# A change to a kernel

A Trainium2 kernel in Tile for eight cores. Each change is traced through the code before it is run; then its result is given, and at the end why.

## The inputs

From the reference program:

~~~python
kernel_name = 'mk_adaln_d1_jaxref_r8_e971c3'
~~~

The reference program's inputs, by name, type and shape, before any split over the cores:

~~~text
L0_attn_x: bfloat16 [1, 2048, 256]
L0_attn_w_qa: bfloat16 [256, 96]
L0_attn_q_a_norm_w: bfloat16 [96]
L0_attn_w_qb: bfloat16 [96, 3072]
L0_attn_w_kva: bfloat16 [256, 128]
L0_attn_kv_a_norm_w: bfloat16 [64]
L0_attn_w_kvb: bfloat16 [64, 4096]
L0_attn_w_o: bfloat16 [2048, 256]
L0_ffn_w_gate: bfloat16 [256, 8]
L0_ffn_wi_0: bfloat16 [8, 256, 128]
L0_ffn_wi_1: bfloat16 [8, 256, 128]
L0_ffn_wo: bfloat16 [8, 128, 256]
L0_c: bfloat16 [1, 256]
L0_wmod: bfloat16 [256, 1536]
~~~

## The kernel

This version passes the check below.

~~~python
import numpy as np
import ml_dtypes
import concourse.bass as bass
from concourse import mybir
BF = mybir.dt.bfloat16
F32 = mybir.dt.float32
ALU = mybir.AluOpType
ACTF = mybir.ActivationFunctionType
GROUPS = [list(range(8))]
S, D, H, NB = 2048, 256, 16, 16
QL, KL, DN, DR = 96, 64, 128, 64
SCALE = 1.0 / np.sqrt(192.0)
def input_shard_spec():
    ax = ("core_a", "core_b", "hbm")
    return {
        "L0_attn_w_qb": (None, ax),
        "L0_attn_w_kvb": (None, ax),
        "L0_attn_w_o": (ax, None),
    }
def _tables():
    inv = (1.0 / (10000.0 ** (np.arange(0, DR, 2, dtype=np.float32) / DR))).astype(np.float32)
    fr = np.outer(np.arange(S, dtype=np.float32), inv)
    emb = np.concatenate((fr, fr), -1)
    cos, sin = np.cos(emb), np.sin(emb)
    tok = np.concatenate((cos, sin), -1).reshape(2, 8, 8, 16, 128)
    tok = tok.transpose(2, 1, 3, 0, 4).reshape(8, 128, 2, 128)
    tra = np.stack((cos.T, sin.T), 1)
    con = np.zeros((128, 10, 128), np.float32)
    con[:, 0] = np.eye(128)
    con[:, 1] = np.triu(np.ones((128, 128)))
    for e in range(8):
        con[e, 2 + e, :] = 1.0
    b = ml_dtypes.bfloat16
    return tok.astype(b), tra.astype(b), con.astype(b)
def kernel(tc, ins, outs):
    nc = tc.nc
    out = outs[0][0]
    x = ins["L0_attn_x"][0]
    tok_np, tra_np, con_np = _tables()
    tok_d = nc.inline_tensor(tok_np, name="tok_tab")
    tra_d = nc.inline_tensor(tra_np, name="tra_tab")
    con_d = nc.inline_tensor(con_np, name="con_tab")
    with tc.sbuf_pool(name="w", bufs=1) as wp, tc.sbuf_pool(name="a", bufs=2) as ap_, \
            tc.psum_pool(name="ps", bufs=1) as pp:
        def wt(shape, dt=BF, name=None):
            return wp.tile(shape, dt, name=name)
        def mm_ps(shape, dt=F32):
            return pp.tile(shape, dt, name="mm", tag="mm", bufs=2)
        pid = nc.sync.partition_id()
        xv = x.rearrange("(b r p) d -> r b p d", r=8, p=16)
        idt = wt([128, 2, 128], name="idt")
        esel = wt([128, 8, 128], name="esel")
        xt = [wt([128, D], name=f"xt{j}") for j in range(2)]
        xo = [None, wt([64, D], name="xo2"), wt([64, D], name="xo3")]
        cs = wt([128, 2, 128], name="cs")
        cT = wt([128, 2], name="cT")
        wmA = wt([128, 2, 512], name="wmA")
        wmB = wt([128, 2, 1024], name="wmB")
        wcat = wt([128, 2, 288], name="wcat")
        wqb = wt([QL, 384], name="wqb")
        wkvb = wt([KL, 512], name="wkvb")
        wo_a = wt([128, 2, 256], name="wo_a")
        wqn_b = wt([QL, 1], name="wqn_b")
        wkn_b = wt([KL, 1], name="wkn_b")
        wqn = wt([QL, 1], F32, name="wqn")
        wkn = wt([128, 1], F32, name="wkn")
        tra = [wt([128, 2, 1024], name=f"tra{j}") for j in range(2)]
        wg = wt([128, 2, 8], name="wg")
        wi0 = [wt([128, 8, 128], name=f"wi0{k}") for k in range(2)]
        wi1 = [wt([128, 8, 128], name=f"wi1{k}") for k in range(2)]
        wo = wt([128, 8, 256], name="wo")
        wm = ins["L0_wmod"][:, :].rearrange("(k p) n -> p k n", p=128)
        nc.scalar.dma_start(out=cT[:], in_=ins["L0_c"][0].rearrange("(k p) -> p k", p=128))
        nc.scalar.dma_start(out=wmA[:], in_=wm[:, :, 0:512])
        nc.sync.dma_start(out=xt[0][:], in_=xv[bass.ds(pid, 1), 0:8])
        nc.sync.dma_start(out=idt[:], in_=con_d[:, 0:2, :])
        nc.sync.dma_start(out=wcat[:, :, 96:224], in_=ins["L0_attn_w_kva"][:, :].rearrange("(k p) n -> p k n", p=128))
        nc.sync.dma_start(out=wcat[:, :, 0:96], in_=ins["L0_attn_w_qa"][:, :].rearrange("(k p) n -> p k n", p=128))
        nc.sync.dma_start(out=cs[:], in_=tok_d[bass.ds(pid, 1)].rearrange("o p j d -> (o p) j d"))
        nc.sync.dma_start(out=xt[1][:], in_=xv[bass.ds(pid, 1), 8:16])
        nc.gpsimd.dma_start(out=wqn_b[:], in_=ins["L0_attn_q_a_norm_w"][:].rearrange("(p o) -> p o", o=1))
        nc.gpsimd.dma_start(out=wkn_b[:], in_=ins["L0_attn_kv_a_norm_w"][:].rearrange("(p o) -> p o", o=1))
        nc.sync.dma_start(out=wqb[:], in_=ins["L0_attn_w_qb"][:, :])
        nc.sync.dma_start(out=wkvb[:], in_=ins["L0_attn_w_kvb"][:, :])
        nc.sync.dma_start(out=tra[0][64:128], in_=tra_d[:, :, 0:1024])
        def after(dma, dep):
            tc.add_manual_dep(dma.ins, dep.ins.name,
                              mybir.DependencyInfo(mybir.DependencyClass.Sync, mybir.DependencyReason.DATA),
                              reason="bulk load after the gather's operands")
        def bulk1(dep):
            after(nc.sync.dma_start(out=wo_a[:], in_=ins["L0_attn_w_o"][:, :].rearrange("(h p) n -> p h n", p=128)), dep)
            after(nc.sync.dma_start(out=wmB[:], in_=wm[:, :, 512:1536]), dep)
        def bulk2(dep):
            after(nc.sync.dma_start(out=tra[1][64:128], in_=tra_d[:, :, 1024:2048]), dep)
            after(nc.sync.dma_start(out=wg[:], in_=ins["L0_ffn_w_gate"][:, :].rearrange("(k p) n -> p k n", p=128)), dep)
            after(nc.sync.dma_start(out=esel[:], in_=con_d[:, 2:10, :]), dep)
            for i in range(1, 3):
                after(nc.sync.dma_start(out=xo[i][:], in_=xv[bass.ds(pid, 1), 4 * i + 4:4 * i + 8]), dep)
            for k in range(2):
                after(nc.sync.dma_start(out=wi0[k][:], in_=ins["L0_ffn_wi_0"][:, 128 * k:128 * k + 128, :].rearrange("e p m -> p e m")), dep)
                after(nc.sync.dma_start(out=wi1[k][:], in_=ins["L0_ffn_wi_1"][:, 128 * k:128 * k + 128, :].rearrange("e p m -> p e m")), dep)
            after(nc.sync.dma_start(out=wo[:], in_=ins["L0_ffn_wo"][:, :, :].rearrange("e p n -> p e n")), dep)
        ident = idt[:, 0]
        tri = idt[:, 1]
        nhalf = wt([128, 4], F32, name="nhalf")
        nc.gpsimd.memset(nhalf[:], -0.5)
        th = wt([128, 2], F32, name="th")
        nc.scalar.activation(out=th[:], in_=cT[:], func=ACTF.Tanh, scale=0.5)
        sc2 = wt([128, 2], F32, name="sc2")
        nc.vector.scalar_tensor_tensor(out=sc2[:], in0=th[:], scalar=1.0, in1=cT[:], op0=ALU.add, op1=ALU.mult)
        sc = wt([128, 2], name="sc")
        nc.vector.tensor_scalar(out=sc[:], in0=sc2[:], scalar1=0.5, scalar2=None, op0=ALU.mult)
        mod = wt([128, 8], F32, name="mod")
        def modcols(wm_, col0, dst):
            ps = mm_ps([128, 4])
            for m in range(4):
                for k in range(2):
                    nc.tensor.matmul(ps[:, m:m + 1], wm_[:, k, col0 + 128 * m:col0 + 128 * m + 128], sc[:, k:k + 1],
                                     start=(k == 0), stop=(k == 1))
            nc.vector.tensor_copy(out=mod[:, dst:dst + 2], in_=ps[:, 0:2])
            nc.vector.tensor_scalar(out=mod[:, dst + 2:dst + 4], in0=ps[:, 2:4], scalar1=1.0, scalar2=None, op0=ALU.add)
        modcols(wmA, 0, 0)
        def rot_cols(dst, src, n):
            d = dst.rearrange("p k (i two) -> p k i two", two=2)
            s = src.rearrange("p k (i two) -> p k i two", two=2)
            nc.gpsimd.tensor_scalar(out=d[:, :, :, 0], in0=s[:, :, :, 1], scalar1=-1.0, scalar2=0.0, op0=ALU.mult, op1=ALU.add)
            nc.gpsimd.tensor_copy(out=d[:, :, :, 1], in_=s[:, :, :, 0])
        rot_cols(wcat[:, :, 224:288], wcat[:, :, 160:224], 64)
        def ln_stats(src, n, tag):
            st = ap_.tile([n, 6], F32, name="st" + tag)
            nc.vector.bn_stats(out=st[:], in_=src)
            mv = ap_.tile([n, 2], F32, name="mv" + tag)
            nc.vector.bn_aggr(out=mv[:], in_=st[:])
            ve = ap_.tile([n, 1], F32, name="ve" + tag)
            nc.vector.tensor_scalar(out=ve[:], in0=mv[:, 1:2], scalar1=1e-5, scalar2=None, op0=ALU.add)
            rs = ap_.tile([n, 1], F32, name="rs" + tag)
            nc.gpsimd.tensor_tensor(out=rs[:], in0=ve[:], in1=nhalf[0:n, 0:1], op=ALU.pow)
            return mv, rs
        def ln_apply(src, stats, mi, n, ps, tag):
            mv, rs = stats
            xn = ap_.tile([n, 256], BF, name="xn" + tag)
            nc.vector.tensor_scalar(out=xn[:], in0=src, scalar1=mv[:, 0:1], scalar2=rs[:], op0=ALU.subtract, op1=ALU.mult)
            hT = ap_.tile([128, 2, n], BF, name="hT" + tag)
            for k in range(2):
                nc.tensor.transpose(ps[:, k], xn[:, 128 * k:128 * k + 128], ident[0:n, 0:n])
            nc.vector.tensor_scalar(out=hT[:, 0], in0=ps[:, 0], scalar1=mod[:, mi + 2:mi + 3],
                                    scalar2=mod[:, mi:mi + 1], op0=ALU.mult, op1=ALU.add)
            nc.scalar.activation(out=hT[:, 1], in_=ps[:, 1], func=ACTF.Identity, scale=mod[:, mi + 3:mi + 4],
                                 bias=mod[:, mi + 1:mi + 2])
            return hT
        kq = [wt([128, 8, 256], name=f"kq{j}") for j in range(2)]
        va = [wt([128, 8, 72], name=f"va{j}") for j in range(2)]
        wvo_all = wt([128, 8, 256], name="wvo_all")
        nc.vector.memset(wkn[:], 1.0)
        nc.vector.tensor_copy(out=wkn[0:64], in_=wkn_b[:])
        nc.vector.tensor_copy(out=wqn[:], in_=wqn_b[:])
        mine = [wt([128, 256], name=f"mine{j}") for j in range(2)]
        kt = [wt([128, 128], name=f"kt{j}") for j in range(2)]
        kT = [wt([128, 4, 8, 16], name=f"kT{i}") for i in range(4)]
        wq = wt([96, 2, 128], name="wq")
        wr = wt([96, 2, 128], name="wr")
        def big(shape, dt=F32):
            return pp.tile(shape, dt, name="s", tag="s", bufs=2)
        def p1_a(j):
            return ln_stats(xt[j][:], 128, "p")
        def p1_b(j, stats):
            return ln_apply(xt[j][:], stats, 0, 128, mm_ps([128, 2, 128], BF), "p")
        def p1_c(j, hT):
            y = big([128, 288])
            for k in range(2):
                nc.tensor.matmul(y[:], hT[:, k], wcat[:, k], start=(k == 0), stop=(k == 1))
            ss = ap_.tile([128, 2], F32, name="ss")
            junk = ap_.tile([128, 96], F32, name="junk")
            nc.scalar.activation(out=junk[:], in_=y[:, 0:96], func=ACTF.Square, scale=float(96 ** -0.5), accum_out=ss[:, 0:1])
            nc.scalar.activation(out=junk[:, 0:64], in_=y[:, 96:160], func=ACTF.Square, scale=0.125, accum_out=ss[:, 1:2])
            kr = ap_.tile([128, 128], F32, name="kr")
            nc.vector.tensor_tensor(out=kr[:], in0=y[:, 160:288], in1=cs[:, j], op=ALU.mult)
            nc.vector.tensor_tensor(out=kt[j][:, 64:128], in0=kr[:, 0:64], in1=kr[:, 64:128], op=ALU.add)
            nc.vector.tensor_scalar(out=ss[:], in0=ss[:], scalar1=1e-6, scalar2=None, op0=ALU.add)
            rr = ap_.tile([128, 2], F32, name="rr")
            nc.gpsimd.tensor_tensor(out=rr[:], in0=ss[:], in1=nhalf[:, 0:2], op=ALU.pow)
            return y, rr
        def p1_d(j, y, rr):
            qn = ap_.tile([128, 96], BF, name="qn")
            nc.vector.tensor_scalar(out=kt[j][:, 0:64], in0=y[:, 96:160], scalar1=rr[:, 1:2], scalar2=None, op0=ALU.mult)
            nc.vector.tensor_scalar(out=qn[:], in0=y[:, 0:96], scalar1=rr[:, 0:1], scalar2=None, op0=ALU.mult)
            return qn
        def p1_e(j, qn):
            ps = big([128, 2, 128], BF)
            nc.tensor.transpose(ps[:, 0], kt[j][:], ident)
            nc.tensor.transpose(ps[0:96, 1], qn[:], ident)
            nc.vector.tensor_scalar(out=mine[j][:, 0:128], in0=ps[:, 0], scalar1=wkn[:], scalar2=None, op0=ALU.mult)
            return nc.scalar.activation(out=mine[j][0:96, 128:256], in_=ps[0:96, 1], func=ACTF.Copy, scale=wqn[:])
        def gather(j):
            with tc.collective(replica_groups=GROUPS, shared_outs=[kq[j][:], va[j][:]], sems=2) as cc:
                s0, s1 = cc.sems
                i0 = cc.remote_dma_broadcast_einops(kq[j][:], mine[j][:], remote_sem=s0, repeat="R p f -> S p R f")
                i1 = cc.remote_dma_broadcast_einops(va[j][:, :, 0:64], kt[j][:, 0:64], remote_sem=s1,
                                                    repeat="R (b p) l -> S (R p) b l", sizes=dict(p=16))
                cc.wait_inc(s0, i0, acquire=[kq[j][:]])
                cc.wait_inc(s1, i1, acquire=[va[j][:]])
        def kview(i):
            j, c = divmod(i, 2)
            return kq[j][:, :, 0:128].rearrange("q r (b p) -> q b r p", p=16)[:, 4 * c:4 * c + 4]
        def absorb_T():
            ps = mm_ps([128, 4, 128], BF)
            for h in range(2):
                nc.tensor.transpose(ps[:, h, 0:96], wqb[:, 192 * h:192 * h + 128], idt[0:96, 0, 0:96])
                nc.tensor.transpose(ps[:, 2 + h, 0:64], wkvb[:, 256 * h:256 * h + 128], idt[0:64, 0, 0:64])
                nc.tensor.transpose(ps[:, 2 + h, 64:128], wkvb[:, 256 * h + 128:256 * h + 256], idt[0:64, 0, 0:64])
            wT = wt([128, 4, 128], name="wT")
            nc.scalar.copy(out=wT[:, 0:2, 0:96], in_=ps[:, 0:2, 0:96])
            nc.scalar.copy(out=wT[:, 2:4], in_=ps[:, 2:4])
            return wT
        def absorb_mm():
            ps = mm_ps([128, 2, 64])
            for h in range(2):
                nc.tensor.matmul(ps[0:96, h], wT[:, h, 0:96], wT[:, 2 + h, 0:64], start=True, stop=True)
            nc.scalar.copy(out=wq[:, :, 0:64], in_=ps[0:96])
        wog = wt([128, 8, 256], name="wog")
        ga = wt([128, 256], F32, name="ga")
        gb = wt([128, 256], F32, name="gb")
        def late_weights():
            scb = wt([128, 2, 128], name="scb")
            for k in range(2):
                nc.vector.tensor_copy(out=scb[:, k], in_=sc[:, k:k + 1].broadcast_to([128, 128]))
            modcols(wmB, 256, 4)
            yield
            for col0, g, nm in ((0, ga, "ga"), (768, gb, "gb")):
                ps = mm_ps([128, 256])
                for k in range(2):
                    nc.tensor.matmul(ps[:], scb[:, k], wmB[:, k, col0:col0 + 256], start=(k == 0), stop=(k == 1))
                mg = wt([128, 256], F32, name=nm + "m")
                sg = wt([128, 256], F32, name=nm + "s")
                nc.vector.tensor_scalar(out=sg[:], in0=ps[:], scalar1=0.0, scalar2=2.0, op0=ALU.is_ge, op1=ALU.mult)
                nc.vector.tensor_scalar(out=sg[:], in0=sg[:], scalar1=-1.0, scalar2=None, op0=ALU.add)
                nc.vector.tensor_tensor(out=mg[:], in0=ps[:], in1=sg[:], op=ALU.mult)
                nc.vector.scalar_tensor_tensor(out=g[:], in0=mg[:], scalar=0.25, in1=sg[:], op0=ALU.max, op1=ALU.mult)
                yield
            ps = mm_ps([128, 256])
            for h in range(2):
                nc.tensor.matmul(ps[64 * h:64 * h + 64], wT[:, 2 + h, 64:128], wo_a[:, h], start=True, stop=True)
            wkn2 = wt([128, 1], F32, name="wkn2")
            wvo = wt([128, 256], name="wvo")
            nc.vector.tensor_copy(out=wkn2[0:64], in_=wkn_b[:])
            nc.vector.tensor_copy(out=wkn2[64:128], in_=wkn_b[:])
            nc.vector.scalar_tensor_tensor(out=wvo[:], in0=ps[:], scalar=wkn2[:], in1=ga[:], op0=ALU.mult, op1=ALU.mult)
            with tc.collective(replica_groups=GROUPS, shared_outs=[wvo_all[:]], sems=1) as cc:
                inc = cc.remote_dma_broadcast_einops(wvo_all[:], wvo[:], remote_sem=cc.sems[0], repeat="R p f -> S p R f")
                cc.wait_inc(cc.sems[0], inc, acquire=[wvo_all[:]])
            yield
            yield
            for e in range(8):
                nc.gpsimd.tensor_tensor(out=wog[:, e], in0=wo[:, e], in1=gb[:], op=ALU.mult)
        o_in = [wt([128, 8, 128], name="oin0"), wt([64, 8, 128], name="oin2"), wt([64, 8, 128], name="oin3")]
        qts = {}
        def qproj(i):
            j, c = divmod(i, 2)
            qa = kq[j][0:96, :, 128:256].rearrange("q r (b p) -> q b r p", p=16)[:, 4 * c:4 * c + 4]
            qt = ap_.tile([128, 2, 512], BF, name="qt")
            qts[i] = qt
            for h in range(2):
                p1 = mm_ps([128, 512])
                nc.tensor.matmul(p1[:], wq[:, h], qa, start=True, stop=True)
                p2 = mm_ps([128, 512])
                nc.tensor.matmul(p2[:], wr[:, h], qa, start=True, stop=True)
                nc.vector.tensor_tensor(out=qt[:, h], in0=p1[:], in1=tra[j][:, 0, 512 * c:512 * c + 512], op=ALU.mult)
                t2 = ap_.tile([128, 512], BF, name="t2")
                nc.vector.tensor_tensor(out=t2[64:128], in0=p2[64:128], in1=tra[j][64:128, 1, 512 * c:512 * c + 512], op=ALU.mult)
                nc.vector.tensor_tensor(out=qt[64:128, h], in0=qt[64:128, h], in1=t2[64:128], op=ALU.add)
                yield
        def attn(i):
            nkb = 4 * i + 4
            qt = qts[i]
            o = [pp.tile([128, 4, 65], F32, name=f"o{h}") for h in range(2)]
            ps_ = {}
            def av(kb):
                j, b = divmod(kb, 8)
                p = ps_.pop(kb)
                for h in range(2):
                    for sb in range(max(0, kb - 4 * i), 4):
                        nc.tensor.matmul(o[h][:, sb], p[:, h, 128 * sb:128 * sb + 128], va[j][:, b, 0:65],
                                         start=(kb == 0 and sb == 0), stop=(kb == 4 * i + sb), skip_group_check=True)
            for kb in range(nkb):
                q0 = 128 * max(0, kb - 4 * i)
                s = big([128, 2, 512])
                kTb = kT[kb // 4][:, kb % 4].rearrange("q r p -> q (r p)")
                for h in range(2):
                    nc.tensor.matmul(s[:, h, q0:512], kTb, qt[:, h, q0:512], start=True, stop=True)
                p = ap_.tile([128, 2, 512], BF, name="p", bufs=5)
                ps_[kb] = p
                nc.scalar.activation(out=p[:, :, q0:512], in_=s[:, :, q0:512], func=ACTF.Exp, scale=float(SCALE))
                if kb >= 4 * i:
                    for h in range(2):
                        nc.vector.tensor_tensor(out=p[:, h, q0:q0 + 128], in0=p[:, h, q0:q0 + 128], in1=tri, op=ALU.mult)
                yield
                if kb >= 2:
                    av(kb - 2)
            av(nkb - 2)
            av(nkb - 1)
            on = ap_.tile([128, 4, 128], BF, name="on")
            for h in range(2):
                rc = ap_.tile([128, 4, 1], F32, name="rc")
                nc.vector.reciprocal(out=rc[:], in_=o[h][:, :, 64:65])
                nc.vector.tensor_tensor(out=on[:, :, 64 * h:64 * h + 64], in0=o[h][:, :, 0:64],
                                        in1=rc[:].broadcast_to([128, 4, 64]), op=ALU.mult)
            dst = (o_in[0][0:64], o_in[0][64:128], o_in[1][:], o_in[2][:])[i]
            with tc.collective(replica_groups=GROUPS, shared_outs=[dst], sems=1) as cc:
                inc = cc.remote_dma_broadcast_einops(dst, on[:], remote_sem=cc.sems[0],
                                                     rearrange="R (S p) b l -> S (b p) R l", sizes=dict(p=16))
                cc.wait_inc(cc.sems[0], inc, acquire=[dst])
        def owner(w):
            n = (128, 64, 64)[w]
            nb = n // 16
            xs = xt[0] if w == 0 else xo[w]
            tag = f"o{w}"
            def psb(shape, dt=F32):
                return mm_ps(shape, dt) if w < 2 else big(shape, dt)
            oT = ap_.tile([128, 8, n], BF, name="oT" + tag, bufs=1)
            for g in range(2):
                ps = psb([128, 4, n], BF)
                for r in range(4):
                    nc.tensor.transpose(ps[:, r], o_in[w][:, 4 * g + r], ident[0:n, 0:n])
                if g == 0 or w < 2:
                    nc.vector.tensor_copy(out=oT[:, 4 * g:4 * g + 4], in_=ps[:])
                else:
                    nc.scalar.copy(out=oT[:, 4 * g:4 * g + 4], in_=ps[:])
            yield
            ps = psb([n, 256])
            for r in range(8):
                nc.tensor.matmul(ps[:], oT[:, r], wvo_all[:, r], start=(r == 0), stop=(r == 7))
            x1 = ap_.tile([n, 256], F32, name="x1" + tag, bufs=1)
            nc.vector.tensor_tensor(out=x1[:], in0=ps[:], in1=xs[:], op=ALU.add)
            stats = ln_stats(x1[:], n, tag)
            yield
            yield
            hT = ln_apply(x1[:], stats, 4, n, psb([128, 2, n], BF), tag)
            yield
            yield
            lg = psb([n, 8])
            for k in range(2):
                nc.tensor.matmul(lg[:], hT[:, k], wg[:, k], start=(k == 0), stop=(k == 1))
            ls = ap_.tile([n, 8], F32, name="ls" + tag)
            nc.vector.tensor_copy(out=ls[:], in_=lg[:])
            m8 = ap_.tile([n, 8], F32, name="m8" + tag)
            nc.vector.max(out=m8[:], in_=ls[:])
            ex = ap_.tile([n, 8], F32, name="ex" + tag)
            nc.vector.tensor_scalar(out=ex[:], in0=ls[:], scalar1=m8[:, 0:1], scalar2=None, op0=ALU.subtract)
            ee = ap_.tile([n, 8], F32, name="ee" + tag)
            nc.scalar.activation(out=ee[:], in_=ex[:], func=ACTF.Exp)
            aa, gT = [], None
            for g in range(2):
                h0 = psb([128, 4, n])
                h1 = psb([128, 4, n])
                for hh, ww in ((h0, wi0), (h1, wi1)):
                    for e in range(4):
                        for k in range(2):
                            nc.tensor.matmul(hh[:, e], ww[k][:, 4 * g + e], hT[:, k], start=(k == 0), stop=(k == 1))
                tt = ap_.tile([128, 4, n], BF, name="tt" + tag)
                nc.scalar.activation(out=tt[:], in_=h0[:], func=ACTF.Tanh, scale=0.5)
                aa_ = ap_.tile([128, 4, n], BF, name="aa" + tag)
                nc.vector.scalar_tensor_tensor(out=aa_[:], in0=tt[:], scalar=1.0, in1=h0[:], op0=ALU.add, op1=ALU.mult)
                bb_ = ap_.tile([128, 4, n], BF, name="bb" + tag)
                nc.vector.tensor_tensor(out=bb_[:], in0=aa_[:], in1=h1[:], op=ALU.mult)
                aa.append(bb_)
                if g == 0:
                    gg = ap_.tile([n, 8], F32, name="gg" + tag)
                    gs = ap_.tile([n, 1], F32, name="gs" + tag)
                    nc.vector.scalar_tensor_tensor(out=gg[:], in0=ls[:], scalar=m8[:, 1:2], in1=ee[:], op0=ALU.is_ge, op1=ALU.mult, accum_out=gs[:])
                    nc.vector.reciprocal(out=gs[:], in_=gs[:])
                    gn = ap_.tile([n, 8], BF, name="gn" + tag)
                    nc.vector.tensor_scalar(out=gn[:], in0=gg[:], scalar1=gs[:], scalar2=0.5, op0=ALU.mult, op1=ALU.mult)
                yield
                if n == 128:
                    yield
            gT = ap_.tile([8, n], BF, name="gT" + tag)
            ps = psb([8, n], BF)
            nc.tensor.transpose(ps[:], gn[:], ident[0:n, 0:n])
            nc.vector.tensor_copy(out=gT[:], in_=ps[:])
            yield
            it = ap_.tile([128, 8, n], BF, name="it" + tag, bufs=1)
            for g in range(2):
                G = psb([128, 4, n])
                for e in range(4):
                    nc.tensor.matmul(G[:, e], esel[0:8, 4 * g + e], gT[:], start=True, stop=True)
                nc.vector.tensor_tensor(out=it[:, 4 * g:4 * g + 4], in0=aa[g][:], in1=G[:], op=ALU.mult)
            yield
            ps = psb([n, 256])
            for e in range(8):
                nc.tensor.matmul(ps[:], it[:, e], wog[:, e], start=(e == 0), stop=(e == 7))
            ym = ap_.tile([n, 256], BF, name="ym" + tag, bufs=1)
            nc.vector.tensor_tensor(out=ym[:], in0=ps[:], in1=x1[:], op=ALU.add)
            ya = ap_.tile([128, nb, 256], BF, name="ya" + tag, bufs=1)
            with tc.collective(replica_groups=GROUPS, shared_outs=[ya[:]], sems=1) as cc:
                inc = cc.remote_dma_broadcast_einops(ya[:], ym[:], remote_sem=cc.sems[0],
                                                     repeat="R (b p) f -> S (R p) b f", sizes=dict(p=16))
                cc.wait_inc(cc.sems[0], inc, acquire=[ya[:]])
            r0 = (0, 1024, 1536)[w]
            nc.sync.dma_start(out=out[r0:r0 + 128 * nb].rearrange("(b q) d -> q b d", q=128), in_=ya[:])
        side = []
        def step():
            while side:
                try:
                    next(side[0])
                    return
                except StopIteration:
                    side.pop(0)
        def drive(main, start=0):
            for t, _ in enumerate(main):
                if t >= start:
                    step()
        def drain(g):
            for _ in g:
                pass
        ET = mybir.EngineType
        with tc.manual_schedule(engines={ET.PE, ET.Activation, ET.DVE, ET.Pool}):
            st0 = p1_a(0)
            for j in range(2):
                nc.gpsimd.memset(mine[j][96:128, 128:256], 0.0)
                nc.gpsimd.memset(va[j][:, :, 64:65], 1.0)
            nc.gpsimd.memset(tra[0][0:64, 0], 1.0)
            h0_ = p1_b(0, st0)
            st1 = p1_a(1)
            y0, rr0 = p1_c(0, h0_)
            nc.gpsimd.memset(wr[:], 0.0)
            h1_ = p1_b(1, st1)
            qn0 = p1_d(0, y0, rr0)
            p1_e(0, qn0)
            wT = absorb_T()
            y1, rr1 = p1_c(1, h1_)
            wqbr = wqb[:].rearrange("p (h n) -> p h n", h=2)[:, :, 128:192]
            gather(0)
            nc.gpsimd.tensor_copy(out=wq[:, :, 64:128], in_=wqbr)
            rot_cols(wr[:, :, 64:128], wqbr, 64)
            nc.gpsimd.memset(tra[1][0:64, 0], 1.0)
            absorb_mm()
            qn1 = p1_d(1, y1, rr1)
            e1 = p1_e(1, qn1)
            bulk1(e1)
            gather(1)
            nc.scalar.copy(out=kT[0][:], in_=kview(0))
            drain(qproj(0))
            nc.vector.tensor_copy(out=kT[1][:], in_=kview(1))
            bulk2(e1)
            q1 = qproj(1)
            side.append(q1)
            drive(attn(0))
            drain(q1)
            def kcopies():
                for i in (2, 3):
                    nc.vector.tensor_copy(out=kT[i][:], in_=kview(i))
                    yield
            q2, q3 = qproj(2), qproj(3)
            side.extend((q2, kcopies(), late_weights()))
            drive(attn(1), 1)
            drain(q2)
            side.append(q3)
            own0 = owner(0)
            side.append(own0)
            drive(attn(2))
            drain(q3)
            drive(attn(3))
            drain(own0)
            drain(owner(1))
            drain(owner(2))
~~~

## The check

Each version is built for the chip and then run in the instruction-level simulator with its race detector on. The run must end, and the outputs must be finite and agree with the reference within bounds. A version can fail by a data race, a semaphore race, a deadlock, NaN or inf, wrong values, a read of memory that it has not written, or a refusal by the build. The simulator fills memory that was never written with NaN and refuses most reads of bytes that still belong to an earlier tile. Tile gives a tile its slot at its first write; tiles of one tag take their slots in the order in which the code first writes them, while other ready work may be reordered; a deadlock over slots is found when the kernel is built.

## Change 1, to the kernel above

~~~diff
--- before.py
+++ after.py
@@ -24,7 +24,8 @@
     cos, sin = np.cos(emb), np.sin(emb)
     tok = np.concatenate((cos, sin), -1).reshape(2, 8, 8, 16, 128)
     tok = tok.transpose(2, 1, 3, 0, 4).reshape(8, 128, 2, 128)
-    tra = np.stack((cos.T, sin.T), 1)
+    tra = np.stack((cos.T, sin.T), 1).reshape(DR, 2, 4, 512).transpose(2, 0, 1, 3)
+    tra = np.concatenate((tra, tra), 1)
     con = np.zeros((128, 10, 128), np.float32)
     con[:, 0] = np.eye(128)
     con[:, 1] = np.triu(np.ones((128, 128)))
@@ -64,7 +65,7 @@
         wkn_b = wt([KL, 1], name="wkn_b")
         wqn = wt([QL, 1], F32, name="wqn")
         wkn = wt([128, 1], F32, name="wkn")
-        tra = [wt([128, 2, 1024], name=f"tra{j}") for j in range(2)]
+        tra = [wt([128, 2, 512], name=f"tra{j}") for j in range(4)]
         wg = wt([128, 2, 8], name="wg")
         wi0 = [wt([128, 8, 128], name=f"wi0{k}") for k in range(2)]
         wi1 = [wt([128, 8, 128], name=f"wi1{k}") for k in range(2)]
@@ -82,27 +83,34 @@
         nc.gpsimd.dma_start(out=wkn_b[:], in_=ins["L0_attn_kv_a_norm_w"][:].rearrange("(p o) -> p o", o=1))
         nc.sync.dma_start(out=wqb[:], in_=ins["L0_attn_w_qb"][:, :])
         nc.sync.dma_start(out=wkvb[:], in_=ins["L0_attn_w_kvb"][:, :])
-        nc.sync.dma_start(out=tra[0][64:128], in_=tra_d[:, :, 0:1024])
+        nc.sync.dma_start(out=tra[0][:], in_=tra_d[0])
         def after(dma, dep):
             tc.add_manual_dep(dma.ins, dep.ins.name,
                               mybir.DependencyInfo(mybir.DependencyClass.Sync, mybir.DependencyReason.DATA),
                               reason="bulk load after the gather's operands")
-        def bulk1(dep):
-            after(nc.sync.dma_start(out=wo_a[:], in_=ins["L0_attn_w_o"][:, :].rearrange("(h p) n -> p h n", p=128)), dep)
-            after(nc.sync.dma_start(out=wmB[:], in_=wm[:, :, 512:1536]), dep)
-        def bulk2(dep):
-            after(nc.sync.dma_start(out=tra[1][64:128], in_=tra_d[:, :, 1024:2048]), dep)
-            after(nc.sync.dma_start(out=wg[:], in_=ins["L0_ffn_w_gate"][:, :].rearrange("(k p) n -> p k n", p=128)), dep)
-            after(nc.sync.dma_start(out=esel[:], in_=con_d[:, 2:10, :]), dep)
-            for i in range(1, 3):
-                after(nc.sync.dma_start(out=xo[i][:], in_=xv[bass.ds(pid, 1), 4 * i + 4:4 * i + 8]), dep)
-            for k in range(2):
-                after(nc.sync.dma_start(out=wi0[k][:], in_=ins["L0_ffn_wi_0"][:, 128 * k:128 * k + 128, :].rearrange("e p m -> p e m")), dep)
-                after(nc.sync.dma_start(out=wi1[k][:], in_=ins["L0_ffn_wi_1"][:, 128 * k:128 * k + 128, :].rearrange("e p m -> p e m")), dep)
-            after(nc.sync.dma_start(out=wo[:], in_=ins["L0_ffn_wo"][:, :, :].rearrange("e p n -> p e n")), dep)
+        bulk = [
+            (tra[1][:], tra_d[1]),
+            (wmB[:], wm[:, :, 512:1536]),
+            (wo_a[:], ins["L0_attn_w_o"][:, :].rearrange("(h p) n -> p h n", p=128)),
+            (tra[2][:], tra_d[2]),
+            (wo[:], ins["L0_ffn_wo"][:, :, :].rearrange("e p n -> p e n")),
+            (tra[3][:], tra_d[3]),
+            (wg[:], ins["L0_ffn_w_gate"][:, :].rearrange("(k p) n -> p k n", p=128)),
+            (wi0[0][:], ins["L0_ffn_wi_0"][:, 0:128, :].rearrange("e p m -> p e m")),
+            (wi0[1][:], ins["L0_ffn_wi_0"][:, 128:256, :].rearrange("e p m -> p e m")),
+            (wi1[0][:], ins["L0_ffn_wi_1"][:, 0:128, :].rearrange("e p m -> p e m")),
+            (wi1[1][:], ins["L0_ffn_wi_1"][:, 128:256, :].rearrange("e p m -> p e m")),
+            (esel[:], con_d[:, 2:10, :]),
+            (xo[1][:], xv[bass.ds(pid, 1), 8:12]),
+            (xo[2][:], xv[bass.ds(pid, 1), 12:16]),
+        ]
+        def load_after(dep):
+            if bulk:
+                dst, src = bulk.pop(0)
+                after(nc.sync.dma_start(out=dst, in_=src), dep)
         ident = idt[:, 0]
         tri = idt[:, 1]
-        nhalf = wt([128, 4], F32, name="nhalf")
+        nhalf = wt([128, 2], F32, name="nhalf")
         nc.gpsimd.memset(nhalf[:], -0.5)
         th = wt([128, 2], F32, name="th")
         nc.scalar.activation(out=th[:], in_=cT[:], func=ACTF.Tanh, scale=0.5)
@@ -131,10 +139,9 @@
             nc.vector.bn_stats(out=st[:], in_=src)
             mv = ap_.tile([n, 2], F32, name="mv" + tag)
             nc.vector.bn_aggr(out=mv[:], in_=st[:])
-            ve = ap_.tile([n, 1], F32, name="ve" + tag)
-            nc.vector.tensor_scalar(out=ve[:], in0=mv[:, 1:2], scalar1=1e-5, scalar2=None, op0=ALU.add)
             rs = ap_.tile([n, 1], F32, name="rs" + tag)
-            nc.gpsimd.tensor_tensor(out=rs[:], in0=ve[:], in1=nhalf[0:n, 0:1], op=ALU.pow)
+            nc.gpsimd.tensor_scalar(out=rs[:], in0=mv[:, 1:2], scalar1=1e-5, scalar2=None, op0=ALU.add)
+            nc.gpsimd.tensor_tensor(out=rs[:], in0=rs[:], in1=nhalf[0:n, 0:1], op=ALU.pow)
             return mv, rs
         def ln_apply(src, stats, mi, n, ps, tag):
             mv, rs = stats
@@ -154,11 +161,14 @@
         nc.vector.memset(wkn[:], 1.0)
         nc.vector.tensor_copy(out=wkn[0:64], in_=wkn_b[:])
         nc.vector.tensor_copy(out=wqn[:], in_=wqn_b[:])
+        ya = [wt([128, n, 256], name=f"ya{n}{k}") for k, n in enumerate((8, 4, 4))]
+        o_in = [wt([128, 8, 128], name="oin0"), wt([64, 8, 128], name="oin2"), wt([64, 8, 128], name="oin3")]
         mine = [wt([128, 256], name=f"mine{j}") for j in range(2)]
         kt = [wt([128, 128], name=f"kt{j}") for j in range(2)]
         kT = [wt([128, 4, 8, 16], name=f"kT{i}") for i in range(4)]
-        wq = wt([96, 2, 128], name="wq")
-        wr = wt([96, 2, 128], name="wr")
+        wn = wt([96, 128], name="wn")
+        wc = wt([96, 2, 64], name="wc")
+        wr = wt([96, 2, 64], name="wr")
         def big(shape, dt=F32):
             return pp.tile(shape, dt, name="s", tag="s", bufs=2)
         def p1_a(j):
@@ -176,9 +186,9 @@
             kr = ap_.tile([128, 128], F32, name="kr")
             nc.vector.tensor_tensor(out=kr[:], in0=y[:, 160:288], in1=cs[:, j], op=ALU.mult)
             nc.vector.tensor_tensor(out=kt[j][:, 64:128], in0=kr[:, 0:64], in1=kr[:, 64:128], op=ALU.add)
-            nc.vector.tensor_scalar(out=ss[:], in0=ss[:], scalar1=1e-6, scalar2=None, op0=ALU.add)
             rr = ap_.tile([128, 2], F32, name="rr")
-            nc.gpsimd.tensor_tensor(out=rr[:], in0=ss[:], in1=nhalf[:, 0:2], op=ALU.pow)
+            nc.gpsimd.tensor_scalar(out=rr[:], in0=ss[:], scalar1=1e-6, scalar2=None, op0=ALU.add)
+            nc.gpsimd.tensor_tensor(out=rr[:], in0=rr[:], in1=nhalf[:, 0:2], op=ALU.pow)
             return y, rr
         def p1_d(j, y, rr):
             qn = ap_.tile([128, 96], BF, name="qn")
@@ -191,14 +201,14 @@
             nc.tensor.transpose(ps[0:96, 1], qn[:], ident)
             nc.vector.tensor_scalar(out=mine[j][:, 0:128], in0=ps[:, 0], scalar1=wkn[:], scalar2=None, op0=ALU.mult)
             return nc.scalar.activation(out=mine[j][0:96, 128:256], in_=ps[0:96, 1], func=ACTF.Copy, scale=wqn[:])
+        cc, sems = None, []
+        def send(dst, src, **pat):
+            sem = sems.pop(0)
+            inc = cc.remote_dma_broadcast_einops(dst, src, remote_sem=sem, **pat)
+            cc.wait_inc(sem, inc, acquire=[dst])
         def gather(j):
-            with tc.collective(replica_groups=GROUPS, shared_outs=[kq[j][:], va[j][:]], sems=2) as cc:
-                s0, s1 = cc.sems
-                i0 = cc.remote_dma_broadcast_einops(kq[j][:], mine[j][:], remote_sem=s0, repeat="R p f -> S p R f")
-                i1 = cc.remote_dma_broadcast_einops(va[j][:, :, 0:64], kt[j][:, 0:64], remote_sem=s1,
-                                                    repeat="R (b p) l -> S (R p) b l", sizes=dict(p=16))
-                cc.wait_inc(s0, i0, acquire=[kq[j][:]])
-                cc.wait_inc(s1, i1, acquire=[va[j][:]])
+            send(kq[j][:], mine[j][:], repeat="R p f -> S p R f")
+            send(va[j][:, :, 0:64], kt[j][:, 0:64], repeat="R (b p) l -> S (R p) b l", sizes=dict(p=16))
         def kview(i):
             j, c = divmod(i, 2)
             return kq[j][:, :, 0:128].rearrange("q r (b p) -> q b r p", p=16)[:, 4 * c:4 * c + 4]
@@ -216,7 +226,7 @@
             ps = mm_ps([128, 2, 64])
             for h in range(2):
                 nc.tensor.matmul(ps[0:96, h], wT[:, h, 0:96], wT[:, 2 + h, 0:64], start=True, stop=True)
-            nc.scalar.copy(out=wq[:, :, 0:64], in_=ps[0:96])
+            nc.scalar.copy(out=wn[:], in_=ps[0:96].rearrange("p h n -> p (h n)"))
         wog = wt([128, 8, 256], name="wog")
         ga = wt([128, 256], F32, name="ga")
         gb = wt([128, 256], F32, name="gb")
@@ -245,30 +255,34 @@
             nc.vector.tensor_copy(out=wkn2[0:64], in_=wkn_b[:])
             nc.vector.tensor_copy(out=wkn2[64:128], in_=wkn_b[:])
             nc.vector.scalar_tensor_tensor(out=wvo[:], in0=ps[:], scalar=wkn2[:], in1=ga[:], op0=ALU.mult, op1=ALU.mult)
-            with tc.collective(replica_groups=GROUPS, shared_outs=[wvo_all[:]], sems=1) as cc:
-                inc = cc.remote_dma_broadcast_einops(wvo_all[:], wvo[:], remote_sem=cc.sems[0], repeat="R p f -> S p R f")
-                cc.wait_inc(cc.sems[0], inc, acquire=[wvo_all[:]])
+            send(wvo_all[:], wvo[:], repeat="R p f -> S p R f")
             yield
             yield
             for e in range(8):
                 nc.gpsimd.tensor_tensor(out=wog[:, e], in0=wo[:, e], in1=gb[:], op=ALU.mult)
-        o_in = [wt([128, 8, 128], name="oin0"), wt([64, 8, 128], name="oin2"), wt([64, 8, 128], name="oin3")]
         qts = {}
         def qproj(i):
             j, c = divmod(i, 2)
             qa = kq[j][0:96, :, 128:256].rearrange("q r (b p) -> q b r p", p=16)[:, 4 * c:4 * c + 4]
             qt = ap_.tile([128, 2, 512], BF, name="qt")
             qts[i] = qt
+            t = []
+            for k, w in enumerate((wc, wr)):
+                ps = mm_ps([128, 512])
+                nc.tensor.matmul(ps[:], w[:].rearrange("p h n -> p (h n)"), qa, start=True, stop=True)
+                t_ = ap_.tile([128, 512], BF, name=f"t{k}")
+                nc.vector.tensor_tensor(out=t_[:], in0=ps[:], in1=tra[i][:, k], op=ALU.mult)
+                t.append(t_)
+            pn = mm_ps([128, 512])
+            nc.tensor.matmul(pn[:], wn[:], qa, start=True, stop=True)
+            yield
             for h in range(2):
-                p1 = mm_ps([128, 512])
-                nc.tensor.matmul(p1[:], wq[:, h], qa, start=True, stop=True)
-                p2 = mm_ps([128, 512])
-                nc.tensor.matmul(p2[:], wr[:, h], qa, start=True, stop=True)
-                nc.vector.tensor_tensor(out=qt[:, h], in0=p1[:], in1=tra[j][:, 0, 512 * c:512 * c + 512], op=ALU.mult)
-                t2 = ap_.tile([128, 512], BF, name="t2")
-                nc.vector.tensor_tensor(out=t2[64:128], in0=p2[64:128], in1=tra[j][64:128, 1, 512 * c:512 * c + 512], op=ALU.mult)
-                nc.vector.tensor_tensor(out=qt[64:128, h], in0=qt[64:128, h], in1=t2[64:128], op=ALU.add)
-                yield
+                if i == 0:
+                    nc.scalar.copy(out=qt[0:64, h], in_=pn[64 * h:64 * h + 64])
+                else:
+                    nc.vector.tensor_copy(out=qt[0:64, h], in_=pn[64 * h:64 * h + 64])
+                nc.vector.tensor_tensor(out=qt[64:128, h], in0=t[0][64 * h:64 * h + 64], in1=t[1][64 * h:64 * h + 64], op=ALU.add)
+            yield
         def attn(i):
             nkb = 4 * i + 4
             qt = qts[i]
@@ -289,10 +303,13 @@
                     nc.tensor.matmul(s[:, h, q0:512], kTb, qt[:, h, q0:512], start=True, stop=True)
                 p = ap_.tile([128, 2, 512], BF, name="p", bufs=5)
                 ps_[kb] = p
-                nc.scalar.activation(out=p[:, :, q0:512], in_=s[:, :, q0:512], func=ACTF.Exp, scale=float(SCALE))
+                for h in ((0, 1), (slice(0, 2),))[i + kb > 0]:
+                    ex = nc.scalar.activation(out=p[:, h, q0:512], in_=s[:, h, q0:512], func=ACTF.Exp, scale=float(SCALE))
                 if kb >= 4 * i:
-                    for h in range(2):
-                        nc.vector.tensor_tensor(out=p[:, h, q0:q0 + 128], in0=p[:, h, q0:q0 + 128], in1=tri, op=ALU.mult)
+                    nc.vector.tensor_tensor(out=p[:, :, q0:q0 + 128], in0=p[:, :, q0:q0 + 128],
+                                            in1=idt[:, 1:2].broadcast_to([128, 2, 128]), op=ALU.mult)
+                if kb % 2 == 0 or i < 2:
+                    load_after(ex)
                 yield
                 if kb >= 2:
                     av(kb - 2)
@@ -305,10 +322,7 @@
                 nc.vector.tensor_tensor(out=on[:, :, 64 * h:64 * h + 64], in0=o[h][:, :, 0:64],
                                         in1=rc[:].broadcast_to([128, 4, 64]), op=ALU.mult)
             dst = (o_in[0][0:64], o_in[0][64:128], o_in[1][:], o_in[2][:])[i]
-            with tc.collective(replica_groups=GROUPS, shared_outs=[dst], sems=1) as cc:
-                inc = cc.remote_dma_broadcast_einops(dst, on[:], remote_sem=cc.sems[0],
-                                                     rearrange="R (S p) b l -> S (b p) R l", sizes=dict(p=16))
-                cc.wait_inc(cc.sems[0], inc, acquire=[dst])
+            send(dst, on[:], rearrange="R (S p) b l -> S (b p) R l", sizes=dict(p=16))
         def owner(w):
             n = (128, 64, 64)[w]
             nb = n // 16
@@ -390,13 +404,9 @@
                 nc.tensor.matmul(ps[:], it[:, e], wog[:, e], start=(e == 0), stop=(e == 7))
             ym = ap_.tile([n, 256], BF, name="ym" + tag, bufs=1)
             nc.vector.tensor_tensor(out=ym[:], in0=ps[:], in1=x1[:], op=ALU.add)
-            ya = ap_.tile([128, nb, 256], BF, name="ya" + tag, bufs=1)
-            with tc.collective(replica_groups=GROUPS, shared_outs=[ya[:]], sems=1) as cc:
-                inc = cc.remote_dma_broadcast_einops(ya[:], ym[:], remote_sem=cc.sems[0],
-                                                     repeat="R (b p) f -> S (R p) b f", sizes=dict(p=16))
-                cc.wait_inc(cc.sems[0], inc, acquire=[ya[:]])
+            send(ya[w][:], ym[:], repeat="R (b p) f -> S (R p) b f", sizes=dict(p=16))
             r0 = (0, 1024, 1536)[w]
-            nc.sync.dma_start(out=out[r0:r0 + 128 * nb].rearrange("(b q) d -> q b d", q=128), in_=ya[:])
+            nc.sync.dma_start(out=out[r0:r0 + 128 * nb].rearrange("(b q) d -> q b d", q=128), in_=ya[w][:])
         side = []
         def step():
             while side:
@@ -413,35 +423,33 @@
             for _ in g:
                 pass
         ET = mybir.EngineType
-        with tc.manual_schedule(engines={ET.PE, ET.Activation, ET.DVE, ET.Pool}):
+        shared = [t[:] for t in (*kq, *ya, *o_in, wvo_all)] + [t[:, :, 0:64] for t in va]
+        with tc.manual_schedule(engines={ET.PE, ET.Activation, ET.DVE, ET.Pool}), \
+                tc.collective(replica_groups=GROUPS, shared_outs=shared, sems=12) as cc:
+            sems = list(cc.sems)
             st0 = p1_a(0)
             for j in range(2):
                 nc.gpsimd.memset(mine[j][96:128, 128:256], 0.0)
                 nc.gpsimd.memset(va[j][:, :, 64:65], 1.0)
-            nc.gpsimd.memset(tra[0][0:64, 0], 1.0)
             h0_ = p1_b(0, st0)
             st1 = p1_a(1)
             y0, rr0 = p1_c(0, h0_)
-            nc.gpsimd.memset(wr[:], 0.0)
             h1_ = p1_b(1, st1)
             qn0 = p1_d(0, y0, rr0)
             p1_e(0, qn0)
+            gather(0)
             wT = absorb_T()
             y1, rr1 = p1_c(1, h1_)
             wqbr = wqb[:].rearrange("p (h n) -> p h n", h=2)[:, :, 128:192]
-            gather(0)
-            nc.gpsimd.tensor_copy(out=wq[:, :, 64:128], in_=wqbr)
-            rot_cols(wr[:, :, 64:128], wqbr, 64)
-            nc.gpsimd.memset(tra[1][0:64, 0], 1.0)
+            nc.gpsimd.tensor_copy(out=wc[:], in_=wqbr)
+            rot_cols(wr[:], wqbr, 64)
             absorb_mm()
             qn1 = p1_d(1, y1, rr1)
             e1 = p1_e(1, qn1)
-            bulk1(e1)
             gather(1)
             nc.scalar.copy(out=kT[0][:], in_=kview(0))
             drain(qproj(0))
             nc.vector.tensor_copy(out=kT[1][:], in_=kview(1))
-            bulk2(e1)
             q1 = qproj(1)
             side.append(q1)
             drive(attn(0))
~~~

### Trace

1. Hunks in order.
   - `_tables`: `tra` becomes four blocks of [128, 2, 512], with the 64 rotary rows stacked twice.
   - Tiles: `tra` is four [128, 2, 512] tiles. `bulk1`/`bulk2` become the 14-entry list `bulk`, issued by `load_after`. `nhalf` shrinks to two columns.
   - `ln_stats` and `p1_c`: the epsilon add moves from VectorE to GpSimd, before a `pow` that is now in place.
   - `ya` moves to pool `w`, `o_in` is created earlier, and `wq`, `wr` become `wn` [96,128], `wc` and `wr` [96,2,64].
   - `send` takes one semaphore from `sems`. One collective with `sems=12` replaces all the separate ones.
   - `absorb_mm` writes `wn`; `qproj` is rebuilt with three matmuls for both heads.
   - `attn`: split first Exp, one broadcast mask multiply, `load_after(ex)`.
   - Main: memsets of `tra` and `wr` go, and `gather(0)` precedes `absorb_T`.

2. Table. `np.stack((cos.T, sin.T), 1)` is [64, 2, 2048]. The reshape gives [64, 2, 4, 512], the transpose (2,0,1,3) gives [4, 64, 2, 512], and the concatenation gives [4, 128, 2, 512]. `tra_d[0]` therefore matches `tra[0][:]`. Row 64h+d carries channel d for tokens 512i to 512i+511, with cos at k=0 and sin at k=1. The removed memsets filled rows 0:64 with ones; does anything still read them as ones? `qproj` reads only `tra[i][:, k]` against rotary products, and all 128 rows come from the DMA.

3. `qproj` layout. `wc` takes `wqbr`, columns 128:192 per head, so its flattened column 64h+n is head h, channel n. `rot_cols(wr[:], wqbr, 64)` covers every even and odd column of `wr`, so the dropped zero memset leaves no unwritten byte. `wn` is written from `ps[0:96]` with the heads flattened, so row 64h+n of `pn` is head h, latent channel n.
   For h=1, `qt[0:64, 1]` takes `pn[64:128]` and `qt[64:128, 1]` takes the sum of `t[0][64:128]` and `t[1][64:128]`. The two SBUF inputs of the add start in the same quadrant, so the hang of the Trainium skill's VectorE page does not arise. Output and input start in different quadrants, as in `wkn2[64:128]` from `wkn_b`; that page's model treats a changed start as a held instruction, not an illegal one. The result equals the former `qt`.

4. PSUM of `qproj`. Tag `mm` has two slots. `ps` for `wc` takes slot 0 and `ps` for `wr` slot 1; `pn` takes slot 0 once the first multiply has read it. `pn` lives over a `yield`: can another `mm` user come between and wait on it? `step` only advances `side[0]`, and the main `attn` uses tags `s`, `o0` and `o1`. `late_weights` follows `q2` in `side`, and `own0` follows `q3`. No other `mm` user intervenes. The banks stay at 2 + 4 + 2 = 8.

5. `absorb_mm`: two matmuls with `start=True` in one bank. The second clears bits, not data, by the Trainium skill's PSUM page, and the first group is already complete. The copy is right.

6. SBUF tags. `qt` has two slots: blocks 0 and 1, then block 2 during `attn(1)`, after `attn(0)` has ended, then block 3 during `attn(2)`. `t0` and `t1` are consumed inside their own `qproj`. No slot cycle appears. Growth is a few hundred bytes to about 2 KiB, with `ya` merely moved, so no sum is needed.

7. Loads. `load_after` runs before each `yield`, and `drive` steps afterwards.
   - `attn(0)`: kb 0 to 3 issue `tra[1]`, `wmB`, `wo_a`, `tra[2]`. `q1` first steps after kb 0, so its read of `tra[1]` follows the write.
   - `attn(1)`: kb 0 to 7 issue `wo`, `tra[3]`, `wg`, the four expert halves and `esel`. `q2` starts at t=1, after `tra[2]`. `late_weights` comes later and finds `wmB`, `wo_a` and `wo` traced.
   - `attn(2)`: kb 0 and kb 2 issue `xo[1]` and `xo[2]`.
   - `q3` runs during `attn(2)`, after `tra[3]`. `own0` follows it, and `owner(1)` comes last.
   That makes 14 loads, all before their reads. Each manual dependency points back to an earlier Exp, which needs no later load, so no cycle arises there.

8. Exp and mask. `((0, 1), (slice(0, 2),))[i + kb > 0]` gives two single-head instructions only for i=0, kb=0. Otherwise one instruction covers both heads. `idt[:, 1:2]` is [128, 1, 128] broadcast to [128, 2, 128], the same triangle for both heads. `av` has its own `h`, so the loop variable does no harm.

9. GpSimd epsilon. `rs` and `rr` are written by `tensor_scalar` and then read and rewritten by `pow`, all in SBUF. Each core touches only its own partitions, and Tile tracks the dependency. `nhalf[:, 0:2]` still fits. `scalar2=None` on GpSimd is new, where `rot_cols` passes both operations. The Trainium skill does not forbid it and the printed lines show no refusal.

10. Semaphores. `send` calls: two gathers of two (4), `wvo_all` (1), four `attn` (4), three `owner` (3). The sum is 12, equal to `sems=12`. Each is used once, so no wait can be met by another send's increment. `cc` and `sems` are rebound in the enclosing function before the first `send`, and the closures see the new values. All cores take them in the same order.

11. Shared outputs. `kq`, `ya`, `o_in`, `wvo_all` and `va[:, :, 0:64]` are each received into once (`o_in[0]` once per half), in uniquely named tiles of a `bufs=1` pool. Can an early peer write meet an older user of those bytes? No earlier tile has them. The local write inside the collective is `va[j][:, :, 64:65]`, disjoint from columns 0:64. Consumers come after `wait_inc(..., acquire=[dst])`, and `va[j][:, b, 0:65]` needs the acquire and the memset, both traced earlier. `mine[j][96:128, 128:256]` is still zeroed before its gather.

12. Source reuse. `on` has two slots and four uses. `attn(2)` rewrites the first slot after that send. If a send's source were freed only when the collective closes, the third `on` would wait for ever. How the builder releases it is not printed. The send is a traced DMA reading `on[:]`, with its own completion, so the printed lines show no such tie. `mine`, `kt`, `wvo` and `ym` are never rewritten after their sends.

13. Order in main. `gather(0)` needs `mine[0]` and `kt[0]`, both finished by `p1_e(0)`. `absorb_T` needs only loaded weights. `wc`, `wr` and `wn` are written before `drain(qproj(0))`. The final output DMA reads `ya[w][:]` after its acquire, still inside the collective.

14. Weighing. No step ends in a fault. The riskiest new access is remote data landing in buffers opened to peers from the start. It is closed by the once-only tiles in `shared` and the per-send `acquire=[dst]`. What remains open is the builder's handling of one long collective, above all the release of `on`. The forecast is that the version passes, with deadlock as the main alternative.

Verdict before the run: it passes the check (chance of passing: 76 in 100).

### Result

The version passed the check.

## Why change 1 passed

A near version read memory that it had not written, or went out of bounds:

~~~text
concourse.bass_interp.WorkerFailure: Worker process crashed during simulation: 1 (exit code 1), 2 (exit code 1), 3 (exit code 1), 4 (exit code 1), 5 (exit code 1), 6 (exit code 1), 7 (exit code 1), 8 (exit code 1)
Worker 1 raised RuntimeError: Attempt to read data for sbuf tensor tra1_124 (id: 25) accessed memory that's uninitialized
(The other workers' errors are in this exception's `raised`, and on stderr.)
~~~

From that version to this one:

~~~diff
--- before.py
+++ after.py
@@ -90,16 +90,16 @@
                               reason="bulk load after the gather's operands")
         bulk = [
+            (tra[1][:], tra_d[1]),
             (wmB[:], wm[:, :, 512:1536]),
             (wo_a[:], ins["L0_attn_w_o"][:, :].rearrange("(h p) n -> p h n", p=128)),
-            (tra[1][:], tra_d[1]),
             (tra[2][:], tra_d[2]),
+            (wo[:], ins["L0_ffn_wo"][:, :, :].rearrange("e p n -> p e n")),
+            (tra[3][:], tra_d[3]),
+            (wg[:], ins["L0_ffn_w_gate"][:, :].rearrange("(k p) n -> p k n", p=128)),
             (wi0[0][:], ins["L0_ffn_wi_0"][:, 0:128, :].rearrange("e p m -> p e m")),
             (wi0[1][:], ins["L0_ffn_wi_0"][:, 128:256, :].rearrange("e p m -> p e m")),
             (wi1[0][:], ins["L0_ffn_wi_1"][:, 0:128, :].rearrange("e p m -> p e m")),
             (wi1[1][:], ins["L0_ffn_wi_1"][:, 128:256, :].rearrange("e p m -> p e m")),
-            (wo[:], ins["L0_ffn_wo"][:, :, :].rearrange("e p n -> p e n")),
-            (wg[:], ins["L0_ffn_w_gate"][:, :].rearrange("(k p) n -> p k n", p=128)),
             (esel[:], con_d[:, 2:10, :]),
-            (tra[3][:], tra_d[3]),
             (xo[1][:], xv[bass.ds(pid, 1), 8:12]),
             (xo[2][:], xv[bass.ds(pid, 1), 12:16]),
@@ -309,5 +309,5 @@
                     nc.vector.tensor_tensor(out=p[:, :, q0:q0 + 128], in0=p[:, :, q0:q0 + 128],
                                             in1=idt[:, 1:2].broadcast_to([128, 2, 128]), op=ALU.mult)
-                if kb % 2 == 0 or i == 0:
+                if kb % 2 == 0 or i < 2:
                     load_after(ex)
                 yield
~~~

The easiest place to break was the new load schedule. The old `bulk2(e1)` issued the second rotary table before `q1` ran; now a load is issued only when `load_after(ex)` pops `bulk`, so list order and pop rate must stay ahead of the generators.

In `attn(0)` the pop precedes `yield`, and `drive` then steps `q1`, which reads `tra[1][:, k]` after the first pop. Here that pop is `(tra[1][:], tra_d[1])`. In the near version it was `wmB`, with `tra[1]` third, at kb 2. `q1` had read it by then, which matches the message naming `tra1_124` as uninitialized. The rule, from code and message: a read issued before its write has no producer to wait for.

Likewise `q3` first steps at t=2 of `attn(2)`. The near version popped `tra[3]` at kb 6 of `attn(2)`, too late (not run, since the first fault stops the run). Here `i < 2` gives eight pops in `attn(1)`, and `tra[3]` comes at kb 1.

The other new risk, one collective, holds: 12 sends take 12 semaphores, one each, every destination region is received into once, and `acquire=[dst]` makes later accesses wait.

On a chip. No chip run of this version is shown, and a pass in the simulator leaves that open.

The trace in hindsight. Step 7 decided it: pops of 4, 8 and 2 make 14, each before its reader. Step 3 is false in one phrase: "Output and input start in different quadrants" follows the h=1 add, whose output and inputs all start at partition 64. The starts differ for the h=0 add (0 to 64) and the h=1 copy (64 to 0). Step 7 is false in two phrases that change nothing: from `attn(2)` on, `load_after` runs only at even kb, not before each `yield`, and `owner(2)`, the reader of `xo[2]`, comes last, not `owner(1)`. The result settles step 9's doubt that `scalar2=None` on GpSimd builds, and step 12's doubt about release of `on`: no deadlock occurred. Both steps rested on builder behaviour not printed. Step 10 holds, 4+1+4+3=12.

To carry over. When prefetches move into a list popped by a loop, number each pop and each generator step, and check that every tile's load is issued before the first step that reads it.
